# A change to a kernel

A Trainium2 kernel in raw Bass. Each change is traced through the code before it is run; then its result is given, and at the end why.

## The inputs

From the reference program:

~~~python
kernel_name = 'mk_decoder_preln_d1_seqx_r4_e43b97'
~~~

The reference program's inputs, by name, type and shape:

~~~text
x: float32 [16, 112, 512]
ctx_2048: float32 [16, 375, 512]
mask_BxS2_ik0: int32 [16, 375]
L0_attn_Wq: float32 [512, 512]
L0_attn_Wk: float32 [512, 512]
L0_attn_Wv: float32 [512, 512]
L0_attn_Wo: float32 [512, 512]
L0_attn_Wdown: float32 [32, 32]
L0_attn_Wup: float32 [32, 32]
L0_xattn_Wq: float32 [512, 512]
L0_xattn_bq: float32 [512]
L0_xattn_Wk: float32 [512, 512]
L0_xattn_bk: float32 [512]
L0_xattn_Wv: float32 [512, 512]
L0_xattn_bv: float32 [512]
L0_xattn_Wo: float32 [512, 512]
L0_xattn_bo: float32 [512]
L0_xattn_ln_gamma: float32 [512]
L0_xattn_ln_beta: float32 [512]
L0_xattn_residual_scale: float32 []
L0_ffn_W1: float32 [2048, 512]
L0_ffn_W2: float32 [512, 2048]
L0_ffn_W3: float32 [2048, 512]
~~~

## The kernel

This version passes the check below. Parts that the changes do not touch are left out, as marked.

~~~python
from contextlib import ExitStack
import concourse.bass as bass
from concourse import mybir
F32 = mybir.dt.float32
F32R = mybir.dt.float32r
I32 = mybir.dt.int32
ALU = mybir.AluOpType
ACT = mybir.ActivationFunctionType
AX_X = mybir.AxisListType.X
B, T, D = 16, 112, 512
S = 375
H, DH = 16, 32
F = 2048
P = 128
KC = D // P
HQ = P // DH
PAIRS = B // 2
PT = 2 * T
QT = HQ * T
KT = 3
KP = S // KT
SE = S + 1
# ... lines 23 to 28 left out
HC = 256
# ... lines 30 to 41 left out
def f32(ap):
    return ap.bitcast(F32)
class Memory:
    def __init__(self, nc, scope):
        self.nc, self.scope = nc, scope
    def sb(self, name, shape, dt=F32):
        return self.scope.enter_context(self.nc.sbuf_tensor(name, shape, dt))
    def ps(self, name, shape, dt=F32):
        return self.scope.enter_context(self.nc.psum_tensor(name, shape, dt))
    def sem(self, name):
        return self.scope.enter_context(self.nc.semaphore(name))
def build_self(nc, dram, w, raw, consts, c, sems):
    UNITS = 4
    FLY_STAGES = ((), (0,), (1,), (2, 3))
    with ExitStack() as scope:
# ... lines 57 to 76 left out
        fly = m.sb("fly", [P, 2, B, BCOL])
# ... lines 78 to 82 left out
        sc = m.ps("sc", [P, 4, 512])
        av = m.ps("av", [P, 2, 512])
# ... lines 85 to 95 stand in the diff
            return x[:, bass.ds((2 * i + j) * D, D)]
        block = scope.enter_context(nc.Block())
        @block.sync
        def _(sp):
            def load(i, j):
                at = bass.ds(held(sp, (2 * i + j) * D), D)
                if not isinstance(i, int):
                    sp.wait_ge(x_in[j], 16 * i)
                sp.dma_start(x[:, at], dram["x"][:, at]).then_inc(x_in[j], 16)
            def fly_load(i):
                at = bass.ds(held(sp, i * B), B)
                if not isinstance(i, int):
                    sp.wait_ge(s["fly_out"], 16 * i)
                sp.dma_start(fly[:, 0], dram["w2"][:, at, :]).then_inc(s["fly_in"], 16)
            def fly_store(i):
                at = bass.ds(held(sp, i * B), B)
                sp.wait_ge(s["fly_step"], 8 * i + 8)
                sp.dma_start(dram["w2_fly"][:, at, :], fly[:, 0]).then_inc(s["fly_out"], 16)
            def store(i, j):
                at, done = bass.ds(held(sp, (2 * i + j) * D), D), held(sp, 2 * i + j + 1)
                sp.wait_ge(s["x1_done"], done)
                if not isinstance(i, int):
                    sp.wait_ge(x1_out[j], 16 * i)
                sp.dma_start(dram["x1"][:, at], x[:, at]).then_inc(x1_out[j], 16)
            sp.dma_start(consts["ident"][:], dram["ident"]).then_inc(s["const_in"], 16)
            load(0, 0)
            load(0, 1)
            sp.dma_start(raw[0][:], dram["wk"]).then_inc(raw_in[0], 16)
            sp.wait_ge(s["zeroed"], 2)
            for g in range(HQ):
                r = slice(DH * g, DH * g + DH)
                sp.dma_start(down_bd[r, r], dram["wdown_t"]).then_inc(s["diag_in"], 16)
                sp.dma_start(up_bd[r, r], dram["wup"]).then_inc(s["diag_in"], 16)
            sp.dma_start(raw[1][:], dram["wq"]).then_inc(raw_in[1], 16)
            sp.wait_ge(s["w_lo_done"], K_SPLIT)
            sp.dma_start(raw[0][:], dram["wv"]).then_inc(raw_in[0], 16)
# ... lines 132 to 134 left out
            sp.dma_start(raw[1][:], dram["wo"]).then_inc(raw_in[1], 16)
# ... lines 136 to 138 left out
                    load(i, j)
            sp.wait_ge(s["v_folded"], KC)
# ... lines 141 to 146 stand in the diff
            store(0, 1)
            with sp.Fori(2, PAIRS) as i:
                fly_store(i - 1)
                fly_load(i)
# ... lines 151 to 167 stand in the diff
                for j in range(2):
                    pool.wait_ge(s["aggr_done"], 2 * i + j + 1)
                    pool.tensor_tensor(veps[:, j], mv[:, j, 1:2], consts["eps"][0:T], ALU.add).then_inc(s["veps_done"], 1)
                    pool.wait_ge(s["veps_done"], 2 * i + j + 1)
                    pool.tensor_tensor(rstd[:, j], veps[:, j], consts["minus_half"][0:T], ALU.pow).then_inc(s["rstd_done"], 1)
            def normalise(i, u):
                pool.wait_ge(s["rtotal_done"], 4 * i + u + 1)
                pool.tensor_tensor(e[:, u % 2], e[:, u % 2],
                                   rtotal[:, u % 2].unsqueeze(2).to_broadcast([T, 8, T]), ALU.mult).then_inc(s["norm_done"], 1)
            def fly_stage(i, n):
                a, b = n % 2, (n + 1) % 2
                st = 1 << n
                src = fly[:, a].rearrange("p (g two s) c -> p two g s c", two=2, s=st)
                dst = fly[:, b].rearrange("p (g two s) c -> p two g s c", two=2, s=st)
                if n == 0:
                    pool.wait_ge(s["fly_in"], 16 * i + 16)
                else:
                    pool.wait_ge(s["fly_step"], 8 * i + 2 * n)
                pool.tensor_tensor(dst[:, 0], src[:, 0], src[:, 1], ALU.add).then_inc(s["fly_step"], 1)
                pool.tensor_tensor(dst[:, 1], src[:, 0], src[:, 1], ALU.subtract).then_inc(s["fly_step"], 1)
# ... lines 188 to 196 left out
            pool.memset(consts["eps"][:], EPS).then_inc(s["zeroed"], 1)
            pool.memset(consts["minus_half"][:], -0.5).then_inc(s["zeroed"], 1)
# ... lines 199 to 352 left out
        def _(act):
# ... lines 354 to 378 left out
            def x_hi(i, j):
                act.wait_ge(s["xt_ready"], 2 * i + j + 1)
                if not known(i, 0):
                    act.wait_ge(s["v_ready"], 2 * i + j - 1)
                act.activation(xt[0][:, :, j * T:(j + 1) * T], gen[1 - j][:, 0:QT].rearrange("p (c t) -> p c t", c=KC),
                               ACT.Copy).then_inc(s["xt_hi_done"], 1)
            def hi(i, name, dst, half):
# ... lines 386 to 388 left out
                act.activation(dst[0][:, 2 * half:2 * half + 2], gen[1 - half][:, 0:2 * PT].rearrange("p (o t) -> p o t", o=2),
                               ACT.Copy).then_inc(s[name + "_hi_done"], 1)
            def split_hi(name, b, loads):
                act.wait_ge(raw_in[b], 16 * loads)
                act.activation(w[name][0][:], raw[b][:], ACT.Copy).then_inc(s["w_hi_done"], 1)
            def folded_hi(name, done):
                for c in range(KC):
                    act.wait_ge(done, c + 1)
                    act.activation(w[name][0][:, c], sc[:, c], ACT.Copy).then_inc(s["w_hi_done"], 1)
            def step(i, more):
                first = known(i, 0)
                if not first:
# ... lines 401 to 409 stand in the diff
                exp(i, 1, 0)
                exp(i, 1, 1)
# ... lines 412 to 420 stand in the diff
                ot_hi(i, 0)
                pt_copy(i, 1)
                exp(i, 2, 0)
                exp(i, 2, 1)
                if more:
                    hi(i + 1, "k", k, 0)
# ... lines 427 to 432 stand in the diff
                exp(i, 3, 1)
                pt_copy(i, 2)
# ... lines 435 to 438 left out
            split_hi("k", 0, 1)
# ... lines 440 to 446 left out
            with act.Fori(1, PAIRS - 1) as i:
# ... lines 448 to 453 stand in the diff
        def _(dve):
            def layernorm_stats(i):
                for j in range(2):
                    dve.wait_ge(x_in[j], 16 * i + 16)
# ... lines 458 to 470 left out
            def x_lo(i, j):
                dve.wait_ge(s["xt_hi_done"], 2 * i + j + 1)
                dve.tensor_tensor(xt[1][:, :, j * T:(j + 1) * T], gen[1 - j][:, 0:QT].rearrange("p (c t) -> p c t", c=KC),
                                  f32(xt[0][:, :, j * T:(j + 1) * T]), ALU.subtract).then_inc(s["xt_lo_done"], 1)
            def lo(i, name, dst, half):
                dve.wait_ge(s[name + "_hi_done"], 2 * i + half + 1)
                dve.tensor_tensor(dst[1][:, 2 * half:2 * half + 2], gen[1 - half][:, 0:2 * PT].rearrange("p (o t) -> p o t", o=2),
                                  f32(dst[0][:, 2 * half:2 * half + 2]), ALU.subtract).then_inc(s[name + "_lo_done"], 1)
# ... lines 479 to 487 left out
            def maximum(i, u):
                b = u % 2
                src = sc[0:T, 2 * b:2 * b + 2, 0:QT].rearrange("t n (h k) -> t n h k", h=HQ)
# ... lines 491 to 506 left out
            def ot_lo(i, u):
                j, b = u // 2, u % 2
                dve.wait_ge(s["ot_hi_done"], 4 * i + u + 1)
                dve.tensor_tensor(ot[1][:, j, 2 * b:2 * b + 2], av[:, b, 0:2 * T].rearrange("p (n t) -> p n t", n=2),
                                  f32(ot[0][:, j, 2 * b:2 * b + 2]), ALU.subtract).then_inc(s["ot_lo_done"], 1)
            def add_x(i, j):
                dve.wait_ge(s["y_ready"], 2 * i + j + 1)
                dve.tensor_tensor(xb(i, j), gen[1][0:T, :], xb(i, j), ALU.add).then_inc(s["x1_done"], 1)
            def split_lo(name, b, count):
                dve.wait_ge(s["w_hi_done"], count)
                dve.tensor_tensor(w[name][1][:], raw[b][:], f32(w[name][0][:]), ALU.subtract).then_inc(s["w_lo_done"], 1)
            def folded_lo(name, count):
                for c in range(KC):
                    dve.wait_ge(s["w_hi_done"], count - KC + c + 1)
                    dve.tensor_tensor(w[name][1][:, c], sc[:, c], f32(w[name][0][:, c]), ALU.subtract).then_inc(s["w_lo_done"], 1)
            def step(i, more, more_stats):
# ... lines 523 to 533 left out
                v_copy(i, 0)
# ... lines 535 to 543 stand in the diff
                    add_x(i - 1, 1)
# ... lines 545 to 549 left out
                ot_lo(i, 0)
# ... lines 551 to 558 stand in the diff
                if more:
                    lo(i + 1, "k", k, 0)
                ot_lo(i, 1)
# ... lines 562 to 567 stand in the diff
                    lo(i + 1, "q", q, 0)
# ... lines 569 to 577 left out
            dve.tensor_copy(fold_q[:], av[:, 0, 0:P]).then_inc(s["folds_copied"], 1)
            dve.tensor_copy(fold_v[:], av[:, 1, 0:P]).then_inc(s["folds_copied"], 1)
            split_lo("k", 0, K_SPLIT)
            folded_lo("q", Q_SPLIT)
            for half in range(2):
                lo(0, "k", k, half)
            dve.wait_ge(s["kbd_zeroed"], 2)
            place_k(0, 0, 0)
            place_k(0, 0, 1)
            folded_lo("v", V_SPLIT)
# ... lines 588 to 593 left out
            step(PAIRS - 2, True, False)
# ... lines 595 to 600 stand in the diff
    with ExitStack() as scope:
# ... lines 602 to 612 left out
        qbd = [m.sb(f"qbd_{n}", [P, KC, HQ, T], F32R) for n in ("hi", "lo")]
        ctx = [m.sb(f"ctx_{n}", [P, KC, SE], F32R) for n in ("hi", "lo")]
        craw = raw[0][:, :, 0:S]
        k = [[m.sb(f"k2_{n}{j}", [P, KC, SE], F32R) for n in ("hi", "lo")] for j in range(2)]
# ... lines 617 to 637 stand in the diff
        av = m.ps("av2", [P, 512])
        z = m.ps("z2", [P, 512])
# ... lines 640 to 649 stand in the diff
            return isinstance(i, int) and i in values
        block = scope.enter_context(nc.Block())
        @block.sync
        def _(sp):
            def context(n):
                at = bass.ds(held(sp, n * KC * S), KC * S)
                if not known(n, 0):
                    sp.wait_ge(s["c_lo_done"], 2 * n)
                sp.dma_start(craw, dram["ctx"][:, at].rearrange("p (c s) -> p c s", c=KC)).then_inc(s["c_in"], 16)
            def pair(i):
                at = bass.ds(held(sp, i * 2 * D), 2 * D)
                if not known(i, 0):
                    sp.wait_ge(s["xn_done"], 2 * i)
                sp.dma_start(xa[:].rearrange("t j d -> t (j d)"), dram["x1"][:, at]).then_inc(s["xa_in"], 16)
# ... lines 664 to 668 left out
            def store(i, j):
                at = bass.ds(held(sp, (2 * i + j) * T), T)
                sp.wait_ge(s["x2_step"], 3 * (2 * i + j) + 3)
                sp.dma_start(dram["x2"][at, :], xr[:, j]).then_inc(x2_out[j], 16)
            def step(i, first, more, more_pairs):
# ... lines 674 to 678 left out
                if more_pairs:
                    pair(i + 2)
                store(i, 0)
                if more:
                    residual(i + 1, 0)
# ... lines 684 to 699 stand in the diff
                step(i, False, True, True)
# ... lines 701 to 706 left out
        def _(pool):
# ... lines 708 to 713 left out
            def sum_tiles(n, u):
                pool.wait_ge(s["exp_done"], 4 * n + u + 1)
                if not (known(n, 0) and u < 2):
                    pool.wait_ge(s["z_done"], 4 * n + u - 1)
                pool.tensor_tensor(esum[:, u % 2], e[:, u % 2, 0], e[:, u % 2, 1], ALU.add).then_inc(s["esum_step"], 1)
                pool.wait_ge(s["esum_step"], 8 * n + 2 * u + 1)
                pool.tensor_tensor(esum[:, u % 2], esum[:, u % 2], e[:, u % 2, 2], ALU.add).then_inc(s["esum_step"], 1)
            def tail_scale(n):
                pool.wait_ge(s["ymv_done"], n + 1)
                for step, (a, b, op) in enumerate(((ymv[:, 1:2], c["rs2"][0:T], ALU.mult), (ysc[:, 0:1], c["eps"][0:T], ALU.add),
                                                   (ysc[:, 1:2], c["minus_half"][0:T], ALU.pow), (ysc[:, 2:3], c["rs"][0:T], ALU.mult))):
                    if step:
                        pool.wait_ge(s["ysc_step"], 4 * n + step)
                    pool.tensor_tensor(ysc[:, step:step + 1], a, b, op).then_inc(s["ysc_step"], 1)
# ... lines 728 to 733 stand in the diff
                pool.wait_ge(s["x2_step"], 3 * n + 2)
                pool.wait_ge(xr_in[j], 16 * i + 16)
                pool.tensor_tensor(xr[:, j], xr[:, j], y[:], ALU.add).then_inc(s["x2_step"], 1)
            def step(i, j, last_pair):
# ... lines 738 to 746 left out
                    tail(i - 1, 1) if j == 0 else tail(i, 0)
# ... lines 748 to 755 stand in the diff
            step(0, 0, False)
# ... lines 757 to 762 left out
            tail_scale(LASTB)
            tail(PAIRS - 1, 1)
        @block.tensor
        def _(pe):
# ... lines 767 to 773 left out
            def project_v(n, kt, g):
# ... lines 775 to 777 left out
                last.then_inc(s["v_ready"], 1)
# ... lines 779 to 792 left out
            def scores(n, j, u):
# ... lines 794 to 796 left out
                for kt in range(KT):
# ... lines 798 to 800 left out
                    last = three_pass(pe, sc[0:KP, r % 4, 0:QT], k[j][0][:, u, kt * KP:(kt + 1) * KP], k[j][1][:, u, kt * KP:(kt + 1) * KP],
                                      qbd[0][:, u].rearrange("p h t -> p (h t)"), qbd[1][:, u].rearrange("p h t -> p (h t)"), True, True)
                    last.then_inc(s["sc_done"], 1)
            def attend(n, j, u):
                pe.wait_ge(s["exp_done"], 4 * n + u + 1)
                if u == 0:
                    pe.wait_ge(s["v_done"], 3 * n + 3)
                    if not known(n, 0):
                        pe.wait_ge(s["on_done"], n)
                for kt in range(KT):
                    for h in range(HQ):
                        head = u * HQ + h
                        last = pe.matmul(av[DH * h:DH * (h + 1), u * T:(u + 1) * T], v[:, j, kt, head * DH:(head + 1) * DH],
                                         e[:, u % 2, kt, h * T:(h + 1) * T], start=(kt == 0), stop=(kt == KT - 1))
# ... lines 815 to 831 stand in the diff
                    last = three_pass(pe, gen[g][0:T, :], ot[0][:, kc], ot[1][:, kc], w["o"][0][:, kc], w["o"][1][:, kc],
                                      kc == 0, kc == KC - 1)
                last.then_inc(s["y_ready"], 1)
            def step(i, j, more, more_pairs):
# ... lines 836 to 843 stand in the diff
                    project_k(n + 1, 1 - j, 0, 1)
# ... lines 845 to 854 left out
                if extra:
                    pe.wait_ge(s["y_done"], n)
# ... lines 857 to 864 left out
                if more:
# ... lines 866 to 870 left out
                    else:
                        pe.wait_ge(s["k_lo_done"], 5) if known(n, 0) else pe.wait_ge(s["y_done"], n)
# ... lines 873 to 888 left out
            def bias():
                pe.wait_ge(s["wide_done"], 1)
                pe.wait_ge(s["xo_in"], 16)
                for kc in range(KC):
                    last = pe.matmul(av[:], bv_wide[:, kc], raw[1][:, kc], start=(kc == 0), stop=(kc == KC - 1))
                last.then_inc(s["bias_ready"], 1)
            pe.wait_ge(s["setup"], 2)
# ... lines 896 to 904 left out
                project_q(0, half, half)
# ... lines 906 to 912 stand in the diff
            step(0, 1, True, True)
            with pe.Fori(1, PAIRS - 1) as i:
                step(i, 0, True, True)
# ... lines 916 to 922 stand in the diff
        def _(act):
            def context_hi(n):
                act.wait_ge(s["c_in"], 16 * n + 16)
                if not known(n, 0):
                    act.wait_ge(s["v_ready"], 3 * n)
                for r in (slice(0, 2), slice(2, KC)):
                    act.activation(ctx[0][:, r, 0:S], craw[:, r], ACT.Copy).then_inc(s["c_hi_done"], 1)
            def k_hi(n, slot, mt, g):
                act.wait_ge(s["k_ready"], 4 * n + mt + 1)
                act.activation(k[slot][0][:, mt], gen[g][:, 0:SE], ACT.Identity, bias=c["bk"][:, mt:mt + 1]).then_inc(s["k_hi_done"], 1)
            def v_copy(n, slot, kt, g):
                act.wait_ge(s["v_ready"], 3 * n + kt + 1)
                act.activation(v[:, slot, kt], gen[g][0:KP, :], ACT.Copy).then_inc(s["v_done"], 1)
            def x_hi(i):
                for j in range(2):
                    act.wait_ge(s["xt_ready"], 2 * i + j + 1)
                    act.activation(xt[0][:, :, j * T:(j + 1) * T], gen[j][:, 0:QT].rearrange("p (c t) -> p c t", c=KC),
                                   ACT.Copy).then_inc(s["xt_hi_done"], 1)
            def q_hi(i, half, g):
                act.wait_ge(s["q_ready"], 2 * i + half + 1)
                for o in range(2):
                    mt = 2 * half + o
                    last = act.activation(q[0][:, mt], gen[g][:, o * PT:(o + 1) * PT], ACT.Identity, bias=c["bq"][:, mt:mt + 1])
                last.then_inc(s["q_hi_done"], 1)
            def place_q(n, j, i):
# ... lines 948 to 950 left out
                for h in range(HQ):
                    r = slice(DH * h, DH * (h + 1))
                    last = act.activation(qbd[0][r, :, h], f32(q[0][r, :, j * T:(j + 1) * T]), ACT.Copy)
                last.then_inc(s["qbd_hi_done"], 1)
# ... lines 955 to 963 stand in the diff
                    act.wait_ge(s["y_ready"], n)
                act.activation(ot[0][:].rearrange("p c t -> p (c t)"), on[:], ACT.Copy).then_inc(s["ot_hi_done"], 1)
# ... lines 966 to 973 stand in the diff
                exp(n, 1)
# ... lines 975 to 990 left out
                if more:
                    place_q(n + 1, 1 - j, i + j)
                    for kt in range(KT):
                        v_copy(n + 1, 1 - j, kt, kt % 2)
# ... lines 995 to 1001 stand in the diff
            act.wait_ge(s["xo_in"], 16)
# ... lines 1003 to 1009 stand in the diff
            context_hi(1)
            step(0, 0, True, True, True)
            step(0, 1, True, True, True)
            with act.Fori(1, PAIRS - 1) as i:
                step(i, 0, True, True, True)
# ... lines 1015 to 1021 stand in the diff
            def context_lo(n):
                for part, r in enumerate((slice(0, 2), slice(2, KC))):
                    dve.wait_ge(s["c_hi_done"], 2 * n + part + 1)
                    dve.tensor_tensor(ctx[1][:, r, 0:S], craw[:, r], f32(ctx[0][:, r, 0:S]), ALU.subtract).then_inc(s["c_lo_done"], 1)
# ... lines 1026 to 1042 left out
            def x_lo(i):
                for j in range(2):
                    dve.wait_ge(s["xt_hi_done"], 2 * i + j + 1)
                    dve.tensor_tensor(xt[1][:, :, j * T:(j + 1) * T], gen[j][:, 0:QT].rearrange("p (c t) -> p c t", c=KC),
                                      f32(xt[0][:, :, j * T:(j + 1) * T]), ALU.subtract).then_inc(s["xt_lo_done"], 1)
            def k_lo(n, slot, mt, g):
                dve.wait_ge(s["k_hi_done"], 4 * n + mt + 1)
                dve.scalar_tensor_tensor(out=k[slot][1][:, mt], in0=gen[g][:, 0:SE], scalar=c["bk"][:, mt:mt + 1],
                                         in1=f32(k[slot][0][:, mt]), op0=ALU.add, op1=ALU.subtract).then_inc(s["k_lo_done"], 1)
# ... lines 1052 to 1055 left out
                    last = dve.scalar_tensor_tensor(out=q[1][:, mt], in0=gen[g][:, o * PT:(o + 1) * PT], scalar=c["bq"][:, mt:mt + 1],
                                                    in1=f32(q[0][:, mt]), op0=ALU.add, op1=ALU.subtract)
# ... lines 1058 to 1066 left out
            def clip(n, u):
# ... lines 1068 to 1070 left out
                for kt in range(KT):
                    r = KT * u + kt
                    dve.wait_ge(s["sc_done"], 12 * n + r + 1)
                    dve.tensor_scalar(e[:, u % 2, kt], sc[0:KP, r % 4, 0:QT], c["bound"][:, bass.ds(n * KT + kt, 1)],
                                      -CLIP / SCALE, ALU.min, ALU.max).then_inc(s["clip_done"], 1)
            def tail_stats(n):
                dve.wait_ge(s["y_ready"], n + 1)
                if not known(n, 0):
                    dve.wait_ge(s["x2_step"], 3 * n)
                dve.tensor_tensor(y[:], gen[1][0:T, :], c["bo_full"][0:T], ALU.add).then_inc(s["y_done"], 1)
                dve.wait_ge(s["y_done"], n + 1)
                dve.bn_stats(yst[:], y[:]).then_inc(s["yst_done"], 1)
                dve.wait_ge(s["yst_done"], n + 1)
                carry_waits(dve, fence[:])
                dve.bn_aggr(ymv[:], yst[:]).then_inc(s["ymv_done"], 1)
# ... lines 1086 to 1100 stand in the diff
                                  ALU.subtract).then_inc(s["ot_lo_done"], 1)
            def step(i, j, more, more_pairs, more_context):
# ... lines 1103 to 1109 stand in the diff
                if not known(n, 0):
# ... lines 1111 to 1131 left out
                    k_lo(n + 1, 1 - j, 3, 0 if extra else 1)
                if extra:
# ... lines 1134 to 1147 stand in the diff
            dve.tensor_scalar(c["bound"][:], c["bound"][:], -CLIP / SCALE, None, ALU.add).then_inc(s["mask_step"], 1)
            dve.tensor_scalar(c["rs"][:], c["rs"][:], 0.0, 0.3, ALU.max, ALU.min).then_inc(s["rs_step"], 1)
            dve.wait_ge(s["rs_step"], 1)
            dve.tensor_tensor(c["rs2"][:], c["rs"][:], c["rs"][:], ALU.mult).then_inc(s["rs_step"], 1)
# ... lines 1152 to 1164 stand in the diff
            step(0, 0, True, True, True)
            step(0, 1, True, True, True)
            with dve.Fori(1, PAIRS - 1) as i:
                step(i, 0, True, True, True)
# ... lines 1169 to 1175 stand in the diff
            tail_apply(LASTB)
def build_ffn(nc, dram, consts, sems):
    with ExitStack() as scope:
# ... lines 1179 to 1187 left out
        raw = [m.sb(f"raw_w{n}", [P, KC, HC]) for n in (1, 3)]
# ... lines 1189 to 1192 left out
        had = m.sb("had", [P, P], F32R)
# ... lines 1194 to 1204 left out
        s = {n: sems.sem("f_" + n) for n in names}
        x_in, w_in = (s["x_in0"], s["x_in1"]), (s["w_in0"], s["w_in1"], s["w_in2"])
# ... lines 1207 to 1211 left out
        def known(i, *values):
            return isinstance(i, int) and i in values
# ... lines 1214 to 1313 left out
                        pe.wait_ge(s["y_done"], FT * c + tile - 1)
# ... lines 1315 to 1345 left out
        def _(act):
# ... lines 1347 to 1351 left out
            def split_hi(c, slot, parts):
                for n in parts:
                    dst, src = ((wg[slot][0][0], raw[0]), (wg[slot][1][0], raw[1]), (fly[0], raw2))[n]
                    act.wait_ge(w_in[n], 16 * c + 16 if n < 2 else 32 * c + 32)
                    if n == 2 and not known(c, 0):
                        act.wait_ge(s["fly_ready"], HT * c)
                    act.activation(dst[:], src[:], ACT.Copy).then_inc(s["w_hi_done"], 1)
# ... lines 1359 to 1395 left out
        def _(dve):
# ... lines 1397 to 1419 left out
            def split_lo(c, slot, parts):
                for n in parts:
                    dst, src = ((wg[slot][0], raw[0]), (wg[slot][1], raw[1]), (fly, raw2))[n]
                    dve.wait_ge(s["w_hi_done"], 3 * c + n + 1)
                    dve.tensor_tensor(dst[1][:], src[:], f32(dst[0][:]), ALU.subtract).then_inc(s["w_lo_done"], 1)
# ... lines 1425 to 1438 left out
                    dve.wait_ge(s["y_ready"], FT * c + tile + 1)
                    part = x[:, tile * D:(tile + 1) * D]
                    dve.tensor_tensor(part, psy[:, tile % 2], part, ALU.add).then_inc(s["y_done"], 1)
# ... lines 1442 to 1472 left out
            dve.tensor_copy(had[:], had_raw[:]).then_inc(s["had_done"], 1)
            split_lo(0, 0, (2,))
# ... lines 1475 to 1482 left out
def build(nc, dram):
    with ExitStack() as root:
        sems = Memory(nc, root)
        consts = {"ident": sems.sb("ident", [P, P]), "eps": sems.sb("eps", [P, 1]), "minus_half": sems.sb("minus_half", [P, 1])}
        with ExitStack() as scope:
# ... lines 1488 to 1494 stand in the diff
def layouts(i):
    import numpy as np
# ... lines 1497 to 1503 left out
        return w.T.reshape(KC, P, CHUNKS, HC).transpose(1, 2, 0, 3).reshape(P, CHUNKS * KC * HC)
# ... lines 1505 to 1517 stand in the diff
        "mask": i["mask_BxS2_ik0"].reshape(B, KT, KP).transpose(2, 0, 1).reshape(KP, B * KT),
        "wq": natural(i["L0_attn_Wq"]), "wk": stationary(i["L0_attn_Wk"]), "wv": natural(i["L0_attn_Wv"]),
        "wo": stationary(i["L0_attn_Wo"]), "wdown_t": i["L0_attn_Wdown"].T, "wup": i["L0_attn_Wup"],
        "xq": stationary(i["L0_xattn_Wq"]), "xk": stationary(i["L0_xattn_Wk"]), "xv": stationary(i["L0_xattn_Wv"]),
        "xo": stationary(i["L0_xattn_Wo"]), "bq": column(i["L0_xattn_bq"]), "bk": column(i["L0_xattn_bk"]),
        "bv": column(i["L0_xattn_bv"]), "bo": i["L0_xattn_bo"].reshape(1, D), "gamma": i["L0_xattn_ln_gamma"].reshape(1, D),
# ... lines 1524 to 1530 stand in the diff
    import concourse.bacc as bacc
    from concourse.bass_utils import run_bass_kernel_spmd
    nc = bacc.Bacc("TRN2", target_bir_lowering=False, num_devices=1)
    arrays = {"in_" + n: np.ascontiguousarray(a) for n, a in layouts({n: np.asarray(a) for n, a in inputs.items()}).items()}
    dram = {n[3:]: nc.dram_tensor(n, a.shape, mybir.dt.from_np(a.dtype), kind="ExternalInput").ap() for n, a in arrays.items()}
    dram["out"] = nc.dram_tensor("out", (TOK, D), F32, kind="ExternalOutput").ap()
    dram["x1"] = nc.dram_tensor("x1", (T, B * D), F32, kind="Internal").ap()
    dram["x2"] = nc.dram_tensor("x2", (TOK, D), F32, kind="Internal").ap()
    dram["w2_fly"] = nc.dram_tensor("w2_fly", (P, PAIRS * B, BCOL), F32, kind="Internal").ap()
    build(nc, dram)
    r = run_bass_kernel_spmd(nc, [arrays], core_ids=[0])
    return r.results[0]["out"].reshape(B, T, D)
~~~

## The check

Each version is built for the chip and then run in the instruction-level simulator with its race detector on. The run must end, and the outputs must be finite and agree with the reference within bounds. A version can fail by a data race, a semaphore race, a deadlock, NaN or inf, wrong values, a read of memory that it has not written, or a refusal by the build. The simulator fills memory that was never written with NaN and refuses most reads of bytes that still belong to an earlier tile.

## Change 1, to the kernel above

~~~diff
--- before.py
+++ after.py
@@ -85,11 +85,11 @@
         names = ("x_in0 x_in1 stats_done aggr_done veps_done rstd_done xn_done xt_ready xt_hi_done xt_lo_done "
                  "k_ready k_hi_done k_lo_done kbd_done q_ready q_hi_done q_lo_done v_ready v_done "
                  "sc_done mx_done bias_done exp_done rtotal_done norm_done pt_ready pt_done av_done "
-                 "ot_hi_done ot_lo_done y_ready x1_done x1_out0 x1_out1 fly_in fly_step fly_out kbd_zeroed "
+                 "ot_hi_done ot_lo_done y_ready x1_done fly_in fly_step fly_out kbd_zeroed "
                  "zeroed diag_in const_in raw_in0 raw_in1 folds_done folds_copied q_folded v_folded w_hi_done w_lo_done").split()
         s = {n: sems.sem("s_" + n) for n in names}
-        x_in, x1_out, raw_in = ((s[n + "0"], s[n + "1"]) for n in ("x_in", "x1_out", "raw_in"))
-        K_SPLIT, Q_SPLIT, V_SPLIT, O_SPLIT, XK_SPLIT, XQ_SPLIT, XV_SPLIT = 1, 1 + KC, 1 + 2 * KC, 2 + 2 * KC, 3 + 2 * KC, 4 + 2 * KC, 5 + 2 * KC
+        x_in, x1_out, raw_in = (s["x_in0"], s["x_in1"]), c["x1_out"], (s["raw_in0"], s["raw_in1"])
+        K_SPLIT, Q_SPLIT, V_SPLIT, O_SPLIT, XK_SPLIT, XQ_SPLIT = 1, 1 + KC, 1 + 2 * KC, 2 + 2 * KC, 3 + 2 * KC, 4 + 2 * KC
         def known(i, *values):
             return isinstance(i, int) and i in values
         def xb(i, j):
@@ -141,6 +141,9 @@
             sp.dma_start(raw[0][:], dram["xk"]).then_inc(raw_in[0], 16)
             sp.wait_ge(s["w_lo_done"], O_SPLIT)
             sp.dma_start(raw[1][:], dram["xq"]).then_inc(raw_in[1], 16)
+            for name, src in (("bk", dram["bk"]), ("bq", dram["bq"]), ("bv", dram["bv"]), ("mask", dram["mask"]),
+                              ("rs", dram["rs"].to_broadcast([P, 1]))):
+                sp.dma_start(c[name][:], src).then_inc(c["small_in"], 16)
             fly_store(0)
             fly_load(1)
             store(0, 0)
@@ -151,17 +154,13 @@
                 for j in range(2):
                     store(i - 1, j)
             sp.wait_ge(s["w_lo_done"], XK_SPLIT)
-            sp.dma_start(raw[0][:], dram["xv"]).then_inc(raw_in[0], 16)
+            sp.dma_start(raw[0][:, :, 0:S], dram["ctx"][:, 0:KC * S].rearrange("p (c s) -> p c s", c=KC)).then_inc(c["c_in"], 16)
             sp.wait_ge(s["w_lo_done"], XQ_SPLIT)
-            sp.dma_start(raw[1][:], dram["xo"]).then_inc(c["xo_in"], 16)
+            sp.dma_start(raw[1][:], dram["xv"]).then_inc(c["xv_in"], 16)
             fly_store(PAIRS - 1)
-            sp.wait_ge(s["w_lo_done"], XV_SPLIT)
-            sp.dma_start(raw[0][:, :, 0:S], dram["ctx"][:, 0:KC * S].rearrange("p (c s) -> p c s", c=KC)).then_inc(c["c_in"], 16)
             for j in range(2):
                 store(PAIRS - 1, j)
             sp.wait_ge(s["fly_out"], 16 * PAIRS)
-            for j in range(2):
-                sp.wait_ge(x1_out[j], 16 * PAIRS)
         @block.gpsimd
         def _(pool):
             def layernorm(i):
@@ -401,9 +400,6 @@
                     ot_hi(i - 1, 2)
                 exp(i, 0, 0)
                 exp(i, 0, 1)
-                if not more:
-                    split_hi("k", 0, 3)
-                    split_hi("q", 1, 3)
                 if not first:
                     pt_copy(i - 1, 3)
                     ot_hi(i - 1, 3)
@@ -412,9 +408,6 @@
                 pt_copy(i, 0)
                 if first:
                     split_hi("o", 1, 2)
-                if not more:
-                    act.wait_ge(s["v_ready"], 2 * PAIRS)
-                    split_hi("v", 0, 4)
                 if more:
                     x_hi(i + 1, 0)
                     x_hi(i + 1, 1)
@@ -427,6 +420,8 @@
                 ot_hi(i, 1)
                 if more:
                     hi(i + 1, "k", k, 1)
+                else:
+                    split_hi("k", 0, 3)
                 exp(i, 3, 0)
                 if more:
                     hi(i + 1, "q", q, 0)
@@ -448,6 +443,7 @@
                 step(i, True)
             step(PAIRS - 1, False)
             ot_hi(PAIRS - 1, 2)
+            split_hi("q", 1, 3)
             pt_copy(PAIRS - 1, 3)
             ot_hi(PAIRS - 1, 3)
         @block.vector
@@ -535,9 +531,6 @@
                 if not first:
                     ot_lo(i - 1, 3)
                 maximum(i, 1)
-                if not more:
-                    split_lo("k", 0, XK_SPLIT)
-                    split_lo("q", 1, XQ_SPLIT)
                 if more:
                     layernorm_apply(i + 1, 1)
                 if not first:
@@ -551,8 +544,6 @@
                 maximum(i, 2)
                 if first:
                     split_lo("o", 1, O_SPLIT)
-                if not more:
-                    split_lo("v", 0, XV_SPLIT)
                 if more_stats:
                     layernorm_stats(i + 2)
                 invert_total(i, 2)
@@ -562,6 +553,8 @@
                 if more:
                     lo(i + 1, "k", k, 1)
                 maximum(i, 3)
+                if not more:
+                    split_lo("k", 0, XK_SPLIT)
                 if more:
                     place_k(i + 1, 0, 0)
                     place_k(i + 1, 0, 1)
@@ -595,6 +588,7 @@
             step(PAIRS - 1, False, False)
             ot_lo(PAIRS - 1, 2)
             add_x(PAIRS - 1, 0)
+            split_lo("q", 1, XQ_SPLIT)
             ot_lo(PAIRS - 1, 3)
             add_x(PAIRS - 1, 1)
 def build_cross(nc, dram, w, raw, c, sems):
@@ -617,21 +611,18 @@
         v = m.sb("v2", [KP, 2, KT, D])
         e = m.sb("e2", [KP, 2, KT, QT])
         esum = m.sb("esum", [KP, 2, QT])
-        rz = m.sb("rz", [P, T])
-        rzx = m.sb("rzx", [P, QT])
+        ones = m.sb("ones", [KP, DH])
+        rz = m.sb("rz", [P, QT])
         on = m.sb("on", [P, QT])
         ot = [m.sb(f"ot2_{n}", [P, KC, T], F32R) for n in ("hi", "lo")]
         y = m.sb("y", [T, D])
         yst = m.sb("yst", [T, 6])
         ymv = m.sb("ymv", [T, 2])
         ysc = m.sb("ysc", [T, 4])
-        bv = m.sb("bv", [P, KC])
         bv_wide = m.sb("bv_wide", [P, KC, P])
         bo = m.sb("bo", [P, D])
-        mask = m.sb("mask", [KP, B * KT], I32)
         maskf = m.sb("maskf", [KP, B * KT])
-        for name, shape in (("bq", [P, KC]), ("bk", [P, KC]), ("bo_full", [P, D]), ("gamma", [P, D]), ("beta", [P, D]),
-                            ("rs", [P, 1]), ("rs2", [P, 1]), ("bound", [KP, B * KT]), ("sel", [P, KC, DH]), ("spread", [P, KC, P])):
+        for name, shape in (("bo_full", [P, D]), ("gamma", [P, D]), ("beta", [P, D]), ("rs2", [P, 1]), ("bound", [KP, B * KT])):
             c[name] = m.sb(name, shape)
         gen = [m.ps(f"gen2_{n}", [P, 512]) for n in range(2)]
         sc = m.ps("sc2", [P, 4, 512])
@@ -640,10 +631,10 @@
         names = ("xa_in xr_in0 xr_in1 x2_out0 x2_out1 stats_done aggr_done veps_done rstd_done xn_done xt_ready "
                  "xt_hi_done xt_lo_done q_ready q_hi_done q_lo_done qbd_hi_done qbd_lo_done c_hi_done c_lo_done "
                  "k_ready k_hi_done k_lo_done v_ready v_done sc_done clip_done exp_done esum_step av_done z_done "
-                 "rz_done zx_ready rzx_done on_done ot_hi_done ot_lo_done y_ready y_done yst_done ymv_done ysc_step "
-                 "d_done x2_step small_in wide_done bias_ready bias_added setup mask_step rs_step xo_hi_done xo_lo_done").split()
+                 "rz_done on_done ot_hi_done ot_lo_done y_ready y_done yst_done ymv_done ysc_step "
+                 "d_done x2_step wide_in xo_in xv_hi_done xv_lo_done wide_done bias_ready bias_added setup mask_step rs_step xo_hi_done xo_lo_done").split()
         s = {n: sems.sem("c_" + n) for n in names}
-        s["c_in"], s["xo_in"] = c["c_in"], c["xo_in"]
+        s.update({n: c[n] for n in ("c_in", "xv_in", "small_in")})
         xr_in, x2_out = (s["xr_in0"], s["xr_in1"]), (s["x2_out0"], s["x2_out1"])
         LASTB = B - 1
         def known(i, *values):
@@ -684,16 +675,16 @@
                 if more_pairs:
                     context(2 * i + 4)
             pair(0)
-            for dst, src in ((bv[:], dram["bv"]), (c["bk"][:], dram["bk"]), (c["bq"][:], dram["bq"]),
-                             (bo[:], dram["bo"].to_broadcast([P, D])), (mask[:], dram["mask"]),
-                             (c["sel"][:], dram["sel"]), (c["spread"][:], dram["spread"]),
-                             (c["rs"][:], dram["rs"].to_broadcast([P, 1])), (c["gamma"][:], dram["gamma"].to_broadcast([P, D])),
-                             (c["beta"][:], dram["beta"].to_broadcast([P, D]))):
-                sp.dma_start(dst, src).then_inc(s["small_in"], 16)
             context(1)
-            pair(1)
+            for dst, name in ((bo, "bo"), (c["gamma"], "gamma"), (c["beta"], "beta")):
+                sp.dma_start(dst[:], dram[name].to_broadcast([P, D])).then_inc(s["wide_in"], 16)
+            sp.wait_ge(s["xv_lo_done"], 1)
+            sp.dma_start(raw[1][:], dram["xo"]).then_inc(s["xo_in"], 16)
             residual(0, 0)
             residual(0, 1)
+            for j in range(2):
+                sp.wait_ge(c["x1_out"][j], 16 * PAIRS)
+            pair(1)
             context(2)
             step(0, True, True, True)
             with sp.Fori(1, PAIRS - 2) as i:
@@ -728,6 +719,8 @@
             def tail(i, j):
                 n = 2 * i + j
                 pool.wait_ge(s["d_done"], n + 1)
+                if known(n, 0):
+                    pool.wait_ge(s["wide_in"], 48)
                 pool.tensor_tensor(y[:], y[:], c["gamma"][0:T], ALU.mult).then_inc(s["x2_step"], 1)
                 pool.wait_ge(s["x2_step"], 3 * n + 1)
                 pool.tensor_tensor(y[:], y[:], c["beta"][0:T], ALU.add).then_inc(s["x2_step"], 1)
@@ -748,8 +741,9 @@
                 sum_tiles(n, 3)
             for n in range(2):
                 pool.memset(f32(ctx[n][:, :, S:SE]), 0.0).then_inc(s["setup"], 1)
-            pool.wait_ge(s["small_in"], 160)
-            pool.tensor_copy(bv_wide[:], bv[:].unsqueeze(2).to_broadcast([P, KC, P])).then_inc(s["wide_done"], 1)
+            pool.memset(ones[:], 1.0).then_inc(s["setup"], 1)
+            pool.wait_ge(s["small_in"], 80)
+            pool.tensor_copy(bv_wide[:], c["bv"][:].unsqueeze(2).to_broadcast([P, KC, P])).then_inc(s["wide_done"], 1)
             layernorm(0)
             for n in range(2):
                 pool.memset(f32(qbd[n][:]), 0.0).then_inc(s["setup"], 1)
@@ -815,17 +809,12 @@
                 last.then_inc(s["av_done"], 1)
             def sums(n, u):
                 pe.wait_ge(s["esum_step"], 8 * n + 2 * u + 2)
-                if u == 0 and not known(n, 0):
-                    pe.wait_ge(s["rzx_done"], n)
+                if not (known(n, 0) and u == 0):
+                    pe.wait_ge(s["rz_done"], 4 * n + u)
                 for h in range(HQ):
-                    last = pe.matmul(z[DH * h:DH * (h + 1), 0:T], c["sel"][0:KP, u], esum[:, u % 2, h * T:(h + 1) * T],
-                                     start=(u == 0), stop=(u == HQ - 1))
+                    last = pe.matmul(z[DH * h:DH * (h + 1), u * T:(u + 1) * T], ones[:], esum[:, u % 2, h * T:(h + 1) * T],
+                                     start=True, stop=True)
                 last.then_inc(s["z_done"], 1)
-            def spread(n):
-                pe.wait_ge(s["rz_done"], n + 1)
-                for u in range(KC):
-                    last = pe.matmul(z[:, u * T:(u + 1) * T], c["spread"][:, u], rz[:], start=True, stop=True)
-                last.then_inc(s["zx_ready"], 1)
             def output(n, g):
                 pe.wait_ge(s["ot_lo_done"], n + 1)
                 for kc in range(KC):
@@ -836,8 +825,6 @@
                 n = 2 * i + j
                 extra = j == 1 and more_pairs
                 scores(n, j, 0)
-                if not known(n, 0):
-                    spread(n - 1)
                 scores(n, j, 1)
                 if more:
                     pe.wait_ge(s["v_done"], 3 * n + 2)
@@ -906,7 +893,7 @@
             for kt in range(KT):
                 pe.wait_ge(s["q_lo_done"], kt + 1) if kt < 2 else pe.wait_ge(s["v_done"], 1)
                 project_v(0, kt, kt % 2)
-            pe.wait_ge(s["small_in"], 160)
+            pe.wait_ge(s["setup"], 5)
             pe.wait_ge(s["bias_added"], 1)
             pe.wait_ge(s["xo_lo_done"], 1)
             step(0, 0, True, True)
@@ -916,7 +903,6 @@
                 step(i, 1, True, True)
             step(PAIRS - 1, 0, True, False)
             step(PAIRS - 1, 1, False, False)
-            spread(LASTB)
             pe.wait_ge(s["y_done"], LASTB)
             output(LASTB, 1)
         @block.scalar
@@ -955,9 +941,6 @@
             def exp(n, u):
                 act.wait_ge(s["clip_done"], 12 * n + 3 * u + 3)
                 act.activation(e[:, u % 2], e[:, u % 2], ACT.Exp, scale=SCALE).then_inc(s["exp_done"], 1)
-            def spread_copy(n):
-                act.wait_ge(s["zx_ready"], n + 1)
-                act.activation(rzx[:], z[:, 0:QT], ACT.Copy).then_inc(s["rzx_done"], 1)
             def out_hi(n):
                 act.wait_ge(s["on_done"], n + 1)
                 if not known(n, 0):
@@ -966,8 +949,6 @@
             def step(i, j, more, more_pairs, more_context):
                 n = 2 * i + j
                 extra = j == 1 and more_pairs
-                if not known(n, 0):
-                    spread_copy(n - 1)
                 exp(n, 0)
                 if not known(n, 0):
                     out_hi(n - 1)
@@ -995,7 +976,9 @@
                 if more_context:
                     context_hi(n + 2)
             context_hi(0)
-            act.wait_ge(s["small_in"], 160)
+            act.wait_ge(s["xv_in"], 16)
+            act.activation(w["v"][0][:], raw[1][:], ACT.Copy).then_inc(s["xv_hi_done"], 1)
+            act.wait_ge(s["small_in"], 80)
             for mt in range(KC):
                 k_hi(0, 0, mt, mt % 2)
             x_hi(0)
@@ -1003,7 +986,7 @@
             act.activation(w["o"][0][:], raw[1][:], ACT.Copy).then_inc(s["xo_hi_done"], 1)
             for half in range(2):
                 q_hi(0, half, half)
-            act.wait_ge(s["setup"], 4)
+            act.wait_ge(s["setup"], 5)
             place_q(0, 0, 0)
             for kt in range(KT):
                 v_copy(0, 0, kt, kt % 2)
@@ -1015,7 +998,6 @@
                 step(i, 1, True, True, True)
             step(PAIRS - 1, 0, True, False, False)
             step(PAIRS - 1, 1, False, False, False)
-            spread_copy(LASTB)
             out_hi(LASTB)
         @block.vector
         def _(dve):
@@ -1086,15 +1068,18 @@
             def tail_apply(n):
                 dve.wait_ge(s["ysc_step"], 4 * n + 4)
                 dve.tensor_scalar(y[:], y[:], ymv[:, 0:1], ysc[:, 3:4], ALU.subtract, ALU.mult).then_inc(s["d_done"], 1)
-            def invert_sums(n):
-                dve.wait_ge(s["z_done"], 4 * n + 4)
-                dve.reciprocal(rz[:], z[:, 0:T]).then_inc(s["rz_done"], 1)
+            def invert_sums(n, u):
+                dve.wait_ge(s["z_done"], 4 * n + u + 1)
+                if u == 0 and not known(n, 0):
+                    dve.wait_ge(s["on_done"], n)
+                cols = slice(u * T, (u + 1) * T)
+                dve.reciprocal(rz[:, cols], z[:, cols]).then_inc(s["rz_done"], 1)
             def normalise(n):
-                dve.wait_ge(s["rzx_done"], n + 1)
+                dve.wait_ge(s["rz_done"], 4 * n + 4)
                 dve.wait_ge(s["av_done"], 4 * n + 4)
                 if not known(n, 0):
                     dve.wait_ge(s["ot_lo_done"], n)
-                dve.tensor_tensor(on[:], av[:, 0:QT], rzx[:], ALU.mult).then_inc(s["on_done"], 1)
+                dve.tensor_tensor(on[:], av[:, 0:QT], rz[:], ALU.mult).then_inc(s["on_done"], 1)
             def out_lo(n):
                 dve.wait_ge(s["ot_hi_done"], n + 1)
                 dve.tensor_tensor(ot[1][:].rearrange("p c t -> p (c t)"), on[:], f32(ot[0][:].rearrange("p c t -> p (c t)")),
@@ -1103,7 +1088,7 @@
                 n = 2 * i + j
                 extra = j == 1 and more_pairs
                 if not known(n, 0):
-                    invert_sums(n - 1)
+                    invert_sums(n - 1, 3)
                 clip(n, 0)
                 if more and not known(n, 0):
                     context_lo(n + 1)
@@ -1134,14 +1119,19 @@
                     q_lo(i + 1, 1, 1)
                 if j == 0 and more_pairs:
                     layernorm_apply(i + 1)
+                invert_sums(n, 0)
                 clip(n, 3)
+                invert_sums(n, 1)
                 if more:
                     place_q(n + 1, 1 - j, i + j)
+                invert_sums(n, 2)
             context_lo(0)
             layernorm_stats(0)
-            dve.wait_ge(s["small_in"], 160)
+            dve.wait_ge(s["xv_hi_done"], 1)
+            dve.tensor_tensor(w["v"][1][:], raw[1][:], f32(w["v"][0][:]), ALU.subtract).then_inc(s["xv_lo_done"], 1)
+            dve.wait_ge(s["small_in"], 80)
             layernorm_apply(0)
-            dve.tensor_copy(maskf[:], mask[:]).then_inc(s["mask_step"], 1)
+            dve.tensor_copy(maskf[:], c["mask"][:]).then_inc(s["mask_step"], 1)
             dve.wait_ge(s["mask_step"], 1)
             dve.tensor_scalar(c["bound"][:], maskf[:], 0.5, 2 * CLIP / SCALE, ALU.is_gt, ALU.mult).then_inc(s["mask_step"], 1)
             dve.wait_ge(s["mask_step"], 2)
@@ -1152,13 +1142,14 @@
             for mt in range(KC):
                 k_lo(0, 0, mt, mt % 2)
             x_lo(0)
+            dve.wait_ge(s["wide_in"], 48)
             dve.wait_ge(s["bias_ready"], 1)
             dve.tensor_tensor(c["bo_full"][:], av[:], bo[:], ALU.add).then_inc(s["bias_added"], 1)
             dve.wait_ge(s["xo_hi_done"], 1)
             dve.tensor_tensor(w["o"][1][:], raw[1][:], f32(w["o"][0][:]), ALU.subtract).then_inc(s["xo_lo_done"], 1)
             for half in range(2):
                 q_lo(0, half, half)
-            dve.wait_ge(s["setup"], 4)
+            dve.wait_ge(s["setup"], 5)
             dve.wait_ge(s["mask_step"], 3)
             place_q(0, 0, 0)
             context_lo(1)
@@ -1169,7 +1160,7 @@
                 step(i, 1, True, True, True)
             step(PAIRS - 1, 0, True, False, False)
             step(PAIRS - 1, 1, False, False, False)
-            invert_sums(LASTB)
+            invert_sums(LASTB, 3)
             normalise(LASTB)
             out_lo(LASTB)
             tail_stats(LASTB)
@@ -1488,7 +1479,10 @@
             m = Memory(nc, scope)
             w = {n: [m.sb(f"w{n}_{part}", [P, KC, D], F32R) for part in ("hi", "lo")] for n in "qkvo"}
             raw = [m.sb(f"raw{n}", [P, KC, D]) for n in range(2)]
-            c = dict(consts, c_in=sems.sem("c_in"), xo_in=sems.sem("xo_in"))
+            c = dict(consts, x1_out=[sems.sem(f"x1_out{j}") for j in range(2)], **{n: sems.sem(n) for n in ("c_in", "xv_in", "small_in")})
+            for name, shape, dt in (("bq", [P, KC], F32), ("bk", [P, KC], F32), ("bv", [P, KC], F32), ("rs", [P, 1], F32),
+                                    ("mask", [KP, B * KT], I32)):
+                c[name] = m.sb(name, shape, dt)
             build_self(nc, dram, w, raw, consts, c, sems)
             build_cross(nc, dram, w, raw, c, sems)
         build_ffn(nc, dram, consts, sems)
@@ -1505,13 +1499,6 @@
     h = np.ones((1, 1), np.float32)
     while h.shape[0] < P:
         h = np.block([[h, h], [h, -h]])
-    r = np.arange(P)
-    sel = np.zeros((P, KC, DH), np.float32)
-    spread = np.zeros((P, KC, P), np.float32)
-    for u in range(KC):
-        sel[:, u, u::KC] = 1.0
-        for g in range(HQ):
-            spread[DH * g + u, u, DH * g:DH * (g + 1)] = 1.0
     return {
         "x": i["x"].transpose(1, 0, 2).reshape(T, B * D),
         "ctx": i["ctx_2048"].transpose(2, 0, 1).reshape(KC, P, B, S).transpose(1, 2, 0, 3).reshape(P, B * KC * S),
@@ -1524,7 +1511,7 @@
         "beta": i["L0_xattn_ln_beta"].reshape(1, D), "rs": i["L0_xattn_residual_scale"].reshape(1, 1),
         "w1": hidden(i["L0_ffn_W1"]), "w3": hidden(i["L0_ffn_W3"]),
         "w2": i["L0_ffn_W2"].T.reshape(B, P, PAIRS, BCOL).transpose(1, 2, 0, 3).reshape(P, PAIRS * B, BCOL),
-        "ident": np.eye(P, dtype=np.float32), "had": h, "sel": sel, "spread": spread,
+        "ident": np.eye(P, dtype=np.float32), "had": h,
     }
 def kernel(**inputs):
     import numpy as np
~~~

### Trace

1. The diff in order.
- Self semaphores: `x1_out0/1` leave the self names and come from `c["x1_out"]`. `XV_SPLIT` goes.
- Self sync: five small DMAs into `c[...]` on `small_in`. `raw[0]` gets ctx after `XK_SPLIT`, and `raw[1]` gets xv after `XQ_SPLIT`. The closing `x1_out` waits go.
- Self ACT/DVE: the xk split moves later in the last step, the xq split moves after it, and the xv split leaves.
- Cross buffers: `ones` [125,32] and `rz` [128,448] come in; `rzx`, `sel`, `spread` and the local small tiles go.
- Cross semaphores: `wide_in`, `xo_in`, `xv_hi_done`, `xv_lo_done` are added.
- Cross sync: wide loads, an xo load after `xv_lo_done`, and `x1_out` waits before `pair(1)`.
- Pool: a `wide_in` wait and the `ones` memset (`setup` reaches 5).
- PE: `sums` writes four column ranges of `z`; `spread` goes.
- ACT: `spread_copy` goes, the xv high part comes in.
- DVE: `invert_sums(n, u)` per group, `normalise` reads `rz`, the xv low part.
- Build and layouts: five tiles in the outer scope; `sel` and `spread` leave.

2. Split counts. KC is 4, so K=1, Q=5, V=9, O=10, XK=11, XQ=12. `raw_in[0]` counts wk, wv, xk = 48 and `split_hi("k", 0, 3)` waits 48. `raw_in[1]` counts wq, wo, xq = 48, matching `split_hi("q", 1, 3)`. ctx enters `raw[0]` only at `w_lo_done` 11, whose last increment is the xk low part, itself behind the high part. xv enters `raw[1]` at 12 in the same way. `w["k"]` and `w["q"]` are last needed for pair 7, whose projections were consumed in step 6 (`hi(i + 1, ...)`). This closes.

3. xv in cross. ACT waits `xv_in` 16 and writes `w["v"][0]`. DVE waits `xv_hi_done` 1 and writes `w["v"][1]`. PE `project_v(0, 0, 0)` waits `q_lo_done` 1, an increment by a DVE instruction later in the queue than the low part. The Trainium skill states that the VectorE queue is strict FIFO, and `q_lo` already signals two writes through its last one. xo overwrites `raw[1]` after `xv_lo_done` 1; ACT and PE read it after `xo_in` 16. Closed.

4. Small and wide loads. Five small DMAs give 80, and every reader waits for 80. Three wide DMAs give 48. DVE waits 48 before `bo[:]`, and Pool waits 48 in `tail(0,0)` before gamma and beta; later tails follow on the same queue. `setup` is 2 ctx + 1 ones + 2 qbd = 5. PE waits 5 before `step(0, 0, ...)`, so `ones` is written before `sums`. Semaphores: self −2, outer +3, cross +1, net +2. The full count is partly left out, but growth is small.

5. `z`. Does PE write the bank while DVE reads it? For n=0: `sums(0,0)` has no `rz_done` wait. `invert_sums(0,0)` waits `z_done` 1 and gives `rz_done` 1. `sums(0,1)` waits `rz_done` 1. For n=5, u=0: PE waits 20, the increment of `invert_sums(4,3)`. For n=15, u=3: PE waits 63, and DVE then waits `z_done` 64. Accesses alternate strictly. `start=True` clears bits only, and each range is a complete one-matmul group, so earlier columns keep their data. Contraction is 125 partitions for both operands; outputs start at 0/32/64/96. Legal.

6. `rz` reuse. `normalise(n)` waits `rz_done` 4n+4 and reads 448 columns. `invert_sums(n+1,0)` waits `on_done` n+1. No stale or half-new read. `normalise` has one PSUM input, `av`, and one SBUF input.

7. Could the new waits form a cycle? `sums(n,1)` now needs `invert_sums(n,0)`, which stands on DVE after the k_lo and q_lo work and before `clip(n,3)`. `sums(n,2)` needs `invert_sums(n,1)`, after `clip(n,3)`, hence after scores group 3. The PE lines that place `sums` are left out, so this stays open without a finding.

8. DRAM x1. `store` waits on `x1_out` only under `if not isinstance(i, int)`. In `Fori(2, PAIRS)` the stores are pairs 1 to 6; store 1 waits 16, and store 6 waits 96, which proves pairs 0 to 5 landed. `store(PAIRS - 1, j)` has integer 7, so no wait. When the self sync stream ends, pair 7 may be in flight. `pair(0)` reads pair 0, which landed; the body of `residual` is left out, but its call names pair 0. `pair(1)` follows `x1_out` 128, all eight stores. The DRAM side closes.

9. The other end of those DMAs is SBUF: `sp.dma_start(dram["x1"][:, at], x[:, at])`. `x` is not a parameter of `build_self`; its declaration is left out, but `Memory.sb` binds allocations to the scope, which closes on return. `x` holds 16·512·4 = 32 KiB per partition. Pair 7 occupies its last 4 KiB. `build_cross` then allocates its own tiles over the freed space. Does any remaining wait prove those bytes were read? `sp.wait_ge(s["fly_out"], 16 * PAIRS)` covers the `fly` stores, issued before the pair-7 x1 stores. The Trainium skill says that completion is not FIFO per issuing engine and that the full semaphore increment is the ordering available. So `fly_out` proves nothing about the pair-7 x1 stores.

10. Which cross writes precede the moved wait? Pool memsets `ctx` tails and `ones` after nothing tied to `x1_out`. Sync issues `pair(0)`, the wide loads and `residual` before waiting. ACT and DVE write `ctx`, `k`, `xt`, `q`, `v` and `e`, and Pool writes `esum`; the first of those writes need pair 0 and contexts 0 and 1, not `pair(1)`. These tiles are therefore first written with no wait on `x1_out` itself. Whichever tile lies on the last 4 KiB of old `x` would be written while the store may still read it, unless another wait covers that store. A barrier at the end of the Block orders engine streams; nothing printed makes it wait for DMA completion.

11. Can layout save it? The exact offset of `x` is left out. Cross holds qbd 14,336 bytes, ctx 12,032, k 24,064, v 12,288, e 10,752 and more, well over 70 KiB of printed tiles from the same base as self's. By layout, `x` escapes only if it sits beyond that footprint. The removed pair of waits had covered this reuse.

12. Weighing. Arithmetic, counts, operands and the `z`/`rz` handshake close. Two points remain: the `sums` placement (unseen) and the in-flight reads of freed `x`. The second follows from printed lines except for the address, and overlap is likely. The forecast is an unordered DMA read of `x` against a cross-phase write. If it passes, the riskiest access is that same store.

Verdict before the run: it fails with a data race (chance of passing: 39 in 100).

### Result

The version passed the check.

## Why change 1 passed

A near version failed with a data race:

~~~text
PsumBankConflict: PSUM bank conflict (core 0): DVE READ(z2) and the earlier PE WRITE(z2) both use PSUM bank 7, partitions 0-31, and nothing orders them: the earlier instruction is PE instruction #2202 and engine DVE is only synchronized with PE instructions through #2201.
Prior Instruction I-3127 :  PE Matmult wait:S[c_esum_step]>=4 out=[dt.float32@z2_set+112:[[512, 32], [1, 112]]] in=[dt.float32@esum_set+448:[[896, 125], [1, 112]], dt.float32@ones_set:[[32, 125], [1, 32]]] start_tensor_calc=True stop_tensor_calc=True tile_size=(128, 32) tile_position=(0, 0) 
[cut]
~~~

From that version to this one:

~~~diff
--- before.py
+++ after.py
@@ -810,6 +810,6 @@
             def sums(n, u):
                 pe.wait_ge(s["esum_step"], 8 * n + 2 * u + 2)
-                if u == 0 and not known(n, 0):
-                    pe.wait_ge(s["rz_done"], 4 * n)
+                if not (known(n, 0) and u == 0):
+                    pe.wait_ge(s["rz_done"], 4 * n + u)
                 for h in range(HQ):
                     last = pe.matmul(z[DH * h:DH * (h + 1), u * T:(u + 1) * T], ones[:], esum[:, u % 2, h * T:(h + 1) * T],
@@ -1122,7 +1122,7 @@
                 invert_sums(n, 0)
                 clip(n, 3)
+                invert_sums(n, 1)
                 if more:
                     place_q(n + 1, 1 - j, i + j)
-                invert_sums(n, 1)
                 invert_sums(n, 2)
             context_lo(0)
~~~

The place most open to breaking was the `z` bank. The old code gathered all four groups in columns `0:T` and read them once; the new code writes four column ranges, and DVE inverts each range while PE still has later groups to issue.

The PSUM page's rule is that TensorE writing and VectorE reading one bank and quadrant at once collide, even at disjoint columns. What prevents it is `if not (known(n, 0) and u == 0): pe.wait_ge(s["rz_done"], 4 * n + u)`. Each write group waits for the previous inversion, and each inversion waits for `z_done` at `4 * n + u + 1`, so the accesses alternate.

The near version waited only at `u == 0`. Its message names a PE write at `z2_set+112`, which is the range of u = 1, waiting `c_esum_step` >= 4, the value for n = 0, u = 1. DVE reading `z2` had synchronized only through the PE instruction before it. The read is likely `invert_sums(0, 0)`, which had waited only for `z_done` 1; the message does not print it.

With the wait per group, `invert_sums(n, 1)` also moved ahead of `place_q`, which lets PE proceed to group 2 sooner. The completed run shows that the new waits form no cycle.

On a chip. No chip run of this version is shown, and a pass in the simulator leaves that open.

The trace in hindsight. Step 8 holds: the printed self sync stream ends without a wait for the last `x1_out` increments, and its DRAM counts are right. Steps 9 to 12 built too much on that. Step 9 took the cross tiles to be allocated over the space of `x`. Step 10 said "nothing printed makes it wait for DMA completion", and step 11 took `x` to overlap cross tiles from a footprint, with no address for `x`. Step 12 called that overlap "likely" and forecast a data race, which the run did not report.

The printed lines do not place `x`; it is not a parameter of `build_self`, and the self declarations shown do not include it. They showed only that the self stream no longer waits on the two `x1_out` semaphores at its end, which is a question, not a finding. The passing run reported no race there, but does not say what accounts for it.

Step 5 closed the real risk correctly, with the right counts: 20 for n = 5, u = 0, and 63 then 64 for n = 15, u = 3. Step 7 left the cycle open, which the run closes.

To carry over. When a single PSUM read after a whole set of matmuls is split into one read per group in the same bank, check that each later group's matmul waits for the previous read, since disjoint columns do not separate a PE write from a DVE read.
